# A change to a kernel

A Trainium2 kernel in Tile for eight cores. Each change is traced through the code before it is run; then its result is given, and at the end why.

## The inputs

From the reference program:

~~~python
kernel_name = 'mk_vit_tower_postln_d1_tok_img768_r4_76e0e3'
~~~

The reference program's inputs, by name, type and shape, before any split over the cores:

~~~text
x: bfloat16 [64, 3, 112, 112]
L0_tok_W: bfloat16 [192, 768]
L0_attn_w_attn: bfloat16 [192, 576]
L0_attn_b_attn: bfloat16 [576]
L0_attn_w_proj: bfloat16 [192, 192]
L0_attn_b_proj: bfloat16 [192]
L0_attn_rel_emb: bfloat16 [511, 16]
L0_ffn_Wg: bfloat16 [8, 192]
L0_ffn_bg: bfloat16 [8]
L0_ffn_Wqkv: bfloat16 [576, 192]
L0_ffn_bqkv: bfloat16 [576]
L0_ffn_Wproj: bfloat16 [192, 192]
L0_ffn_bproj: bfloat16 [192]
L0_ffn_A: bfloat16 [8, 16, 192]
L0_ffn_ba: bfloat16 [8, 16]
L0_ffn_Bm: bfloat16 [8, 576, 16]
L0_ffn_bb: bfloat16 [8, 576]
~~~

## The kernel

This version passes the check below.

~~~python
import numpy as np
import ml_dtypes
import concourse.bass as bass
import concourse.tile as tile
from concourse import mybir
from concourse.libnrt import PhysicalAddress, get_dma_mask_from_physical, logical_to_physical_core_id
BF = mybir.dt.bfloat16
F16 = mybir.dt.float16
F32 = mybir.dt.float32
ACTF = mybir.ActivationFunctionType
ALU = mybir.AluOpType
AX = mybir.AxisListType
T = 49
NP = 4
W = 64
NT = 8 * W
BIG = -1.0e30
ORDER = """
WM7 XR00 XR01 XP00 XP01 XE002 XE001 WT0 XE010 XE000 WT1 XR11 XE012 ED02 XE011 XR10 WE1:A XP11 WE0:D XP10 XE111
ED10 EM0 XE101 XE110 XE100 XE112 XE102 EM1 EE0:D EL0 QD000 Q00 EE1:A KW QD010 Q01 EL1 Qk00:A KX Qw00:A QD020
Qd00:D Q02 Qv01:A Qv00:A Qk01:D Qp00:P SA00 Qw02:A Qw01:D PC Qv02:A Qd01:D KY Qk02:D SB00 Qp01:D TM000 PCf:A
Sn00 PA Qp02:P QD030 Q03 PCe:D Sd00 Qd02:P SA01 Qv03:A PAe:D TT00 Qk03:D Qw03:D SB01 E00 Te00 Qp03:D PB Qd03:D
Sn01 Y00 PBe:A TM010 PD Sd01 Yl00 SA02 Yx00 PDe0:A SB02 Yy00 TT01 Sn02 PDe1:A Z00 Sd02 SA03 Te01 Zs00 SB03 E01
Zm00 Sn03 Y01 Zl00 TM020 Zx00 Yl01 TT02 Zh00 Yx01 Sd03 UD00 U0 Te02 E02 Yy01 Uh0:D Z01 Ul0 Y02 UD11 Zs01 Yl02
G0 Zm01 TM031 Yx02 Ga0 Zl01 Gb0 TT03 Zx01 Yy02 Gx0 Zh01 Z02 Gk0 Te03 Gr0 U1 Gw0 E03 Zs02 Uh1:A Gz0 Y03 Ul1 H0
Yl03 Zm02 G1 Hb0:D Yx03 Ha0:D Zl02 Ga1 Yy03 UD22 Zx02 Gb1 Zh02 Gx1 Z03 Gk1 U2 Gr1 Zs03 UD31 Uh2:A Gw1 Zm03 Gz1
Zl03 Ul2 H1 Zx03 Zh03 G2 Hb1:A Ha1:A Ga2 U3 Gb2 QD101 Uh3:A Q10 Gx2 Ul3 Gk2 G3 Gr2 Qk10:A QD111 Gw2 Ga3 Qv10:A
Q11 Gz2 Qd10:P Qw10:A Gb3 Qp10:D Gx3 H2 Gk3 Qk11:A Gr3 SA10 Gw3 Hb2:A Qp11:P Qd11:D Ha2:A TM100 SB10 Qv11:A Gz3
QD120 Q12 Qw11:A Sn10 H3 Qk12:A Sd10 SA11 Hb3:A SB11 Qd12:D Qp12:P Ha3:A TT10 Qw12:A Sn11 Qv12:A QD130 Q13 Te10
Sd11 SA12 Qk13:A TM110 SB12 TT11 Qv13:A Qd13:D Qw13:A Sn12 E11 Te11 E10 Y10 Qp13:D SA13 Sd12 Yl10 TM120 Y11
Yx10 SB13 TT12 Yl11 Yy10 Yx11 Sn13 Z10 Te12 E12 Yy11 Sd13 Y12 TM130 Z11 Zs10 Yl12 TT13 Zm10 Yx12 Zs11 Zl10 Yy12
Zx10 E13 Zm11 Te13 Zh10 O0 Z12 Zl11 Zs12 Y13 Zx11 Zm12 Zh11 O1 Yl13 Zl12 Yx13 Zx12 Yy13 Zh12 O2 Z13 Zs13 Zm13
Zl13 Zx13 Zh13 O3
"""
def input_shard_spec():
    return {"x": (("core_a", "core_b", "hbm"), None, None, None)}
def _consts():
    p = np.arange(128)
    ident = np.eye(128, dtype=np.float32)
    half = p // 64
    tok = p % 64
    ok = tok < T
    obd = ((half[:, None] == half[None, :]) & ok[:, None] & ok[None, :]).astype(np.float32)
    c = np.arange(32)
    obd32 = ((half[:, None] == (c // 16)[None, :]) & ok[:, None]).astype(np.float32)
    j = np.arange(T)
    i2 = ((tok[:, None] == j[None, :])).astype(np.float32)
    mask_s = np.where(j[None, :] > np.minimum(tok, T - 1)[:, None], BIG, 0.0).astype(np.float32)
    mask_t = np.where((tok[:, None] > j[None, :]) & ok[:, None], BIG, 0.0).astype(np.float32)
    slot_img = (p // 16) % 2
    sel = np.stack([(slot_img == 0), (slot_img == 1)], 1).astype(np.float32)
    mv4 = np.stack([((p // 16) % 4 == v) for v in range(4)], 1).astype(np.float32)
    parts = [("ident", ident), ("mv4", mv4), ("i2", i2), ("mask_s", mask_s), ("mask_t", mask_t), ("obd", obd),
             ("obd32", obd32), ("sel", sel)]
    offs, o = {}, 0
    for n, a in parts:
        offs[n] = (o, a.shape[1])
        o += a.shape[1]
    o += o % 2
    blob = np.zeros((128, o), np.float32)
    for n, a in parts:
        blob[:, offs[n][0]:offs[n][0] + a.shape[1]] = a
    return blob.astype(ml_dtypes.bfloat16), offs
def _ap(t, dims, offset=0):
    a = t
    return bass.AP(tensor=a.tensor, offset=a.offset + offset, ap=[list(a.ap[0])] + [list(d) for d in dims])
def kernel(tc: tile.TileContext, ins: dict, outs: list) -> None:
    nc = tc.nc
    out = outs[0]
    PE, ACT, DVE, POOL = nc.tensor, nc.scalar, nc.vector, nc.gpsimd
    blob, offs = _consts()
    cdram = nc.inline_tensor(blob, name="kconst")
    def cp(eng, o, i):
        if eng is ACT:
            ACT.copy(out=o, in_=i)
        else:
            eng.tensor_copy(out=o, in_=i)
    import contextlib
    with contextlib.ExitStack() as es:
        es.enter_context(nc.allow_low_precision("16-bit matmul operands"))
        wp = es.enter_context(tc.tile_pool(name="w", bufs=1))
        sb = es.enter_context(tc.tile_pool(name="sb", bufs=4))
        ps = es.enter_context(tc.tile_pool(name="ps", bufs=1, space=bass.MemoryType.PSUM))
        def bank(name):
            return ps.tile([128, 512], F32, tag="mm", bufs=4, name=name)
        def two(tag, name, dt=F32):
            return ps.tile([128, 2, 512 if dt is F32 else 1024], dt, tag=tag, name=name)
        ACT.preload_act_table_set("natural_log_exp_and_others")
        xs = wp.tile([84, 2, 1792], BF, name="xs")
        xv = ins["x"][:, :, :, :].flatten().rearrange("(h p f) -> p h f", h=2, p=84)
        ws = wp.tile([96, 2, 768], BF, name="ws")
        cs = wp.tile([128, blob.shape[1] - 128], BF, name="cs")
        idt = wp.tile([128, 128], BF, name="idt")
        wa = wp.tile([97, 2, 576], BF, name="wa")
        wa1 = wp.tile([97, 2, 2, 64], BF, name="wa1")
        rel = wp.tile([128, 16, 16], BF, name="rel")
        eb = [wp.tile([97, 192], BF, name=f"eb{a}") for a in range(2)]
        wqx = wp.tile([64, 9, 224], BF, name="wqx")
        las = wp.tile([128, 192], BF, name="las")
        wgs = wp.tile([8, 192], BF, name="wgs")
        bmx = wp.tile([64, 8, 9, 16], BF, name="bmx")
        bmr = wp.tile([64, 9, 96], BF, name="bmr")
        wq2 = wp.tile([128, 2, 576], BF, name="wq2")
        wg2 = wp.tile([97, 2, 136], BF, name="wg2")
        bm2 = wp.tile([104, 576], BF, name="bm2")
        wps = wp.tile([96, 2, 192], BF, name="wps")
        rv = ins["L0_attn_rel_emb"][0:T - 1, :]
        bmv = ins["L0_ffn_Bm"][:, :, :]
        SP = nc.sync
        zz = wp.tile([128, 512], BF, name="zz")
        wpj = [wp.tile([128, 2, 3, 192], BF, name=f"wpj{a}") for a in range(2)]
        DVE.memset(zz[:], 0.0)
        POOL.memset(rel[:], 0.0)
        POOL.memset(wpj[0][:], 0.0)
        SP.dma_start(out=xs[:, 0, :], in_=xv[:, 0, :])
        nc.scalar.dma_start(out=idt[:], in_=cdram[:, 0:128])
        SP.dma_start(out=ws[:], in_=ins["L0_tok_W"][:, :].rearrange("(c p) d -> p c d", p=96))
        nc.scalar.dma_start(out=xs[:, 1, :], in_=xv[:, 1, :])
        SP.dma_start(out=wa[0:96, :, :], in_=ins["L0_attn_w_attn"][:, :].rearrange("(c p) o -> p c o", p=96))
        nc.scalar.dma_start(out=wa[96:97, 0, :], in_=ins["L0_attn_b_attn"][:].unsqueeze(0))
        SP.dma_start(out=cs[:], in_=cdram[:, 128:])
        SP.dma_start(out=rel[1:T, 4:16, :],
                     in_=bass.AP(tensor=rv.tensor, offset=rv.offset, ap=[[16, T - 1], [0, 12], [1, 16]]))
        SP.dma_start(out=eb[0][96:97, :], in_=ins["L0_attn_b_proj"][:].unsqueeze(0))
        SP.dma_start(out=wqx[:, :, 0:192], in_=ins["L0_ffn_Wqkv"][:, :].rearrange("(k p) c -> p k c", p=64))
        SP.dma_start(out=las[:], in_=ins["L0_ffn_A"][:, :, :].rearrange("e r c -> (e r) c"))
        SP.dma_start(out=wgs[:], in_=ins["L0_ffn_Wg"][:, :])
        SP.dma_start(out=bmx[:].rearrange("p e k r -> p (e k) r"),
                     in_=bass.AP(tensor=bmv.tensor, offset=bmv.offset, ap=[[16, 64], [1024, 72], [1, 16]]))
        for v in range(4):
            for ii in range(2):
                r = 32 * v + 16 * ii
                SP.dma_start(out=wpj[0][r:r + 16, ii, :, :],
                             in_=ins["L0_attn_w_proj"][:, :].rearrange("(g p) c -> p g c", p=64)[16 * v:16 * v + 16, :, :])
        SP.dma_start(out=wps[:], in_=ins["L0_ffn_Wproj"][:, :].rearrange("(k p) c -> p k c", p=96))
        SP.dma_start(out=wg2[96:97, 0, 0:8], in_=ins["L0_ffn_bg"][:].unsqueeze(0))
        SP.dma_start(out=wg2[96:97, 0, 8:136], in_=ins["L0_ffn_ba"][:, :].rearrange("e r -> (e r)").unsqueeze(0))
        bq = ins["L0_ffn_bqkv"][:]
        bb = ins["L0_ffn_bb"][:, :]
        for rows, dst, src, n in ((1, wq2[96:97, 0, :], bq, 0), (8, bm2[96:104, :], bb, 576)):
            for c0, o0, step, wd in ((0, 0, 192, 128), (256, 128, 192, 64)):
                SP.dma_start(out=dst[:, c0:c0 + 2 * wd].rearrange("p (a b) -> p a b", a=2),
                             in_=bass.AP(tensor=src.tensor, offset=src.offset + o0,
                                         ap=[[n or 576, rows], [step, 2], [1, wd]]))
            SP.dma_start(out=dst[:, 384:576],
                         in_=bass.AP(tensor=src.tensor, offset=src.offset + 384, ap=[[n or 576, rows], [1, 192]]))
        SP.dma_start(out=eb[1][96:97, :], in_=ins["L0_ffn_bproj"][:].unsqueeze(0))
        def C(n, rows=128):
            o, w = offs[n]
            return cs[0:rows, o - 128:o - 128 + w]
        hT = [wp.tile([128, 2, NT], F16, name=f"hT{a}") for a in range(2)]
        hlo = [wp.tile([96, 2, NT], F16, name=f"hlo{a}") for a in range(2)]
        hwT = wp.tile([104, NT], F16, name="hwT")
        qq = [wp.tile([128, 2, 4, 2 * W], F16, name=f"qq{p}") for p in range(NP)]
        vb = [wp.tile([128, 12, 32], F16, name=f"vb{p}") for p in range(NP)]
        yT = [wp.tile([128, 168], F16, name=f"yT{p}") for p in range(NP)]
        eps = wp.tile([128, 1], F32, name="eps")
        idf = wp.tile([128, 128], F32, name="idf")
        id16 = wp.tile([128, 128], F16, name="id16")
        wT = wp.tile([128, 6, 192], BF, name="wT")
        xT = wp.tile([128, 2, 2, 3, 4 * W], BF, name="xT")
        wpp = wp.tile([96, 24, 2, 16], BF, name="wpp")
        otile = wp.tile([128, NP, 192], BF, name="otile")
        mx = wp.tile([128, 4, 2, T], F16, name="mx")
        i2x = wp.tile([128, T, 12], BF, name="i2x")
        sel32 = wp.tile([128, 2], F32, name="sel32")
        p64 = lambda v: v.rearrange("p (n t) -> p n t", t=W)[:, :, T:W]
        for p in range(NP):
            DVE.memset(vb[p][:], 0.0)
        DVE.memset(hT[0][96:97, 0, :], 1.0)
        POOL.memset(p64(hlo[0][:].rearrange("p c t -> p (c t)")), 0.0)
        POOL.memset(p64(hT[0][0:96, :, :].rearrange("p c t -> p (c t)")), 0.0)
        for p in range(NP):
            POOL.memset(p64(qq[p][:].rearrange("p g v t -> p (g v t)")), 0.0)
            POOL.memset(yT[p][:, 147:168], 0.0)
        POOL.memset(eps[:], 1e-5)
        POOL.tensor_copy(out=wa1[0:96, :, :, :],
                         in_=wa[0:96, :, 0:384].rearrange("p c (a b) -> p c a b", a=2)[:, :, :, 128:192])
        POOL.tensor_copy(out=wa1[96:97, 0, :, :],
                         in_=wa[96:97, 0, 0:384].rearrange("p (a b) -> p a b", a=2)[:, :, 128:192])
        POOL.tensor_copy(out=mx[:], in_=C("mv4").unsqueeze(2).unsqueeze(3).broadcast_to([128, 4, 2, T]))
        POOL.tensor_copy(out=i2x[:], in_=C("i2").unsqueeze(2).broadcast_to([128, T, 12]))
        POOL.tensor_copy(out=sel32[:], in_=C("sel"))
        POOL.tensor_copy(out=idf[:], in_=idt[:])
        POOL.tensor_copy(out=id16[:], in_=idt[:])
        POOL.memset(hT[1][96:97, 0, :], 1.0)
        for t in eb:
            POOL.memset(t[0:96, 96:192], 0.0)
            POOL.tensor_copy(out=t[0:96, 0:96], in_=idt[0:96, 0:96])
        def KW():
            POOL.tensor_copy(out=wqx[:, :, 192:224].rearrange("p k (e r) -> p k e r", e=2),
                             in_=bmx[:, 0:2, :, :].rearrange("p e k r -> p k e r"))
        def KX():
            POOL.tensor_copy(out=bmr[:].rearrange("p k (e r) -> p k e r", e=6),
                             in_=bmx[:, 2:8, :, :].rearrange("p e k r -> p k e r"))
        def KY():
            POOL.tensor_copy(out=wpp[:], in_=wps[:].rearrange("p k c -> p (k c)").rearrange(
                "p (n d) -> p n d", d=16).unsqueeze(2).broadcast_to([96, 24, 2, 16]))
        def toks(v, i0, n):
            return v[:, i0 * W:(i0 + n) * W].rearrange("p (i t) -> p i t", i=n)[:, :, 0:T]
        def sl(p):
            return slice(2 * p * W, (2 * p + 2) * W)
        def mm(o, lhsT, rhs, start=False, stop=False):
            PE.matmul(o, lhsT=lhsT, rhs=rhs, start=start, stop=stop, skip_group_check=True)
        def mk(n, dt=F32):
            return ps.tile([128, 512 if dt is F32 else 1024], dt, tag="mm", bufs=4, name=n)
        live = {}
        def WM(n):
            w_ps = mk("warm")
            for i in range(n):
                mm(w_ps[:], zz[:, 0:128], zz[:], True, True)
        def DU():
            WM(1)
        def XR(h, q):
            xr = live["xr", h, q] = sb.tile([84, 7, 8, 16], BF, name="xr")
            cp((DVE, ACT)[q], xr[:], xs[:, h, q * 896:q * 896 + 896].rearrange("p (y w z) -> p w y z", y=8, w=7))
        def XP(h, q):
            xr = live["xr", h, q]
            x_ps = live["x", h, q] = two(("S", "ST")[q], "xps", BF)[:, 0, :] if h else mk("xps", BF)[:]
            for w in range(7):
                PE.transpose(x_ps[:, w * 84:w * 84 + 84], xr[:, w, :, :].rearrange("p y z -> p (y z)"), idt[0:84, 0:84])
        def XE(h, q, c):
            src = _ap(live["x", h, q], [[21, 4], [1, 7], [84, 7]], offset=c * 7)
            dst = xT[:, h, q, c, :].rearrange("p (b t) -> p b t", t=W)[:, :, 0:T].rearrange("p b (y x) -> p b y x", y=7)
            cp((ACT, DVE)[q], dst, src)
        def WT(u):
            wt_ps = live["w", u] = mk("wtps", BF)[:, 0:576].rearrange("p (k c) -> p k c", k=3)
            for k in range(3):
                for c in range(2):
                    kk = u * 3 + k
                    PE.transpose(wt_ps[:, k, c * 96:(c + 1) * 96], ws[:, c, kk * 128:(kk + 1) * 128], idt[0:96, 0:96])
        def WE(u, eng):
            cp(eng, wT[:, u * 3:u * 3 + 3, :], live["w", u])
        def fill(t, n):
            for i in range(n):
                mm(t[:], zz[:, 0:128], zz[:], True, True)
        def ED(h, n):
            fill(live.setdefault(("h", h), mk("hps")), n)
        def EM(h):
            h_ps = live["h", h]
            for m in range(2):
                n = 0
                for c in range(3):
                    for q in range(2):
                        mm(h_ps[0:96, m * 196:m * 196 + 196], wT[:, c * 2 + q, m * 96:(m + 1) * 96],
                           toks(xT[:, h, q, c, :], 0, 4), n == 0 and m == 0, n == 5)
                        n += 1
        def hview(t, h):
            return t[0:96, :, 4 * h * W:4 * (h + 1) * W].rearrange("p c (i t) -> p c i t", t=W)[:, :, :, 0:T]
        def EE(h, eng):
            cp(eng, hview(hT[0], h), live["h", h][0:96, 0:392].rearrange("p (c i t) -> p c i t", c=2, t=T))
        def EL(h):
            DVE.tensor_tensor(out=hview(hlo[0], h), in0=live["h", h][0:96, 0:392].rearrange("p (c i t) -> p c i t", c=2, t=T),
                              in1=hview(hT[0], h), op=ALU.subtract)
        qdst = {0: 0, 1: 64, 3: 128, 4: 192, 2: 256, 5: 320, 6: 384, 7: 448, 8: 512}
        def PA():
            t_ps = live["pa"] = mk("wqps", BF)
            for k in range(9):
                PE.transpose(t_ps[0:96, qdst[k]:qdst[k] + 64], wqx[:, k, 0:96], idt[0:64, 0:64])
        def PAe(eng):
            cp(eng, wq2[0:96, 0, :], live["pa"][0:96, 0:576])
        def PB():
            t_ps = live["pb"] = mk("wqps", BF)
            for k in range(9):
                PE.transpose(t_ps[:, qdst[k]:qdst[k] + 64], wqx[:, k, 96:224], idt[0:64, 0:64])
        def PBe(eng):
            cp(eng, wq2[:, 1, :], live["pb"][:, 0:576])
        def PC():
            t_ps = live["pc"] = mk("bmps", BF)
            for k in range(9):
                PE.transpose(t_ps[0:96, qdst[k]:qdst[k] + 64], bmr[:, k, :], idt[0:64, 0:64])
            g = t_ps[0:96, 576:848].rearrange("p (c o) -> p c o", c=2)
            for c in range(2):
                PE.transpose(g[:, c, 8:136], las[:, c * 96:(c + 1) * 96], idt[:])
            for c in range(2):
                PE.transpose(g[:, c, 0:8], wgs[:, c * 96:(c + 1) * 96], idt[0:8, 0:8])
        def PCe(eng):
            cp(eng, wg2[0:96, :, :], live["pc"][0:96, 576:848].rearrange("p (c o) -> p c o", c=2))
        def PCf(eng):
            cp(eng, bm2[0:96, :], live["pc"][0:96, 0:576])
        def PD():
            t_ps = live["pd"] = mk("wpps", BF)
            for g in range(3):
                for k in range(2):
                    PE.transpose(t_ps[:, g * 192 + k * 96:g * 192 + (k + 1) * 96],
                                 wpp[:, k * 12 + g * 4:k * 12 + g * 4 + 4, :, :].rearrange("p n i d -> p (n i d)"),
                                 idt[0:96, 0:96])
        def PDe(ii, eng):
            src = live["pd"][:, 0:576].rearrange("p (g c) -> p g c", g=3)
            if eng is ACT:
                ACT.activation(out=wpj[1][:, ii, :, :], in_=src, func=ACTF.Copy, scale=sel32[:, ii:ii + 1])
            else:
                DVE.tensor_scalar(out=wpj[1][:, ii, :, :], in0=src, scalar1=sel32[:, ii:ii + 1], scalar2=None,
                                  op0=ALU.mult)
        qks, pts, h2s, tgs, dds, yzs = {}, {}, {}, {}, {}, {}
        def Q(a, p):
            h = hT[a]
            m_ps = live["q", p]
            t0 = toks(h[0:97, 0, :], 2 * p, 2)
            t1 = toks(h[0:(128 if a else 96), 1, :], 2 * p, 2)
            for u in range(3):
                o = m_ps[:, u * 2 * T:(u + 1) * 2 * T]
                if a:
                    mm(o, wq2[0:97, 0, u * 128:u * 128 + 128], t0, u == 0)
                    mm(o, wq2[:, 1, u * 128:u * 128 + 128], t1)
                    mm(o, bm2[:, u * 128:u * 128 + 128], toks(hwT[:], 2 * p, 2), False, True)
                else:
                    w0 = wa1[0:97, 0, :, :].rearrange("p a b -> p (a b)") if u == 2 else wa[0:97, 0, u * 192:u * 192 + 128]
                    w1 = wa1[0:96, 1, :, :].rearrange("p a b -> p (a b)") if u == 2 else wa[0:96, 1, u * 192:u * 192 + 128]
                    mm(o, w0, t0, u == 0)
                    mm(o, w1, t1, False, u == 0)
                    if u:
                        mm(o, rel[:].rearrange("p s d -> p (s d)")[:, (64 if u == 1 else 0):(192 if u == 1 else 128)],
                           idt[:, 0:T].unsqueeze(1).broadcast_to([128, 2, T]), False, True)
            v_ps = m_ps[:, 6 * T:6 * T + 192]
            if a:
                mm(v_ps, h[0:97, 0, sl(p)], wq2[0:97, 0, 384:576])
                mm(v_ps, h[:, 1, sl(p)], wq2[:, 1, 384:576])
                mm(v_ps, hwT[:, sl(p)], bm2[:, 384:576], False, True)
            else:
                mm(v_ps, h[0:97, 0, sl(p)], wa[0:97, 0, 384:576])
                mm(v_ps, h[0:96, 1, sl(p)], wa[0:96, 1, 384:576], False, True)
        def QD(a, p, n):
            live["q", p] = mk("qkv")
            fill(live["q", p], n)
        def Qk(a, p, eng):
            qk = qks[a, p] = sb.tile([128, 3, 2, T], F16, name="qk")
            cp(eng, qk[:], live["q", p][:, 0:6 * T].rearrange("p (u i t) -> p u i t", u=3, t=T))
        def Qm(eng, a, p, g, r):
            o = qq[p][128 - r:128, g, :, :].rearrange("p v (i t) -> p v i t", t=W)[:, :, :, 0:T]
            eng.tensor_tensor(out=o, in0=qks[a, p][0:r, 2 * g, :, :].unsqueeze(1).broadcast_to([r, 4, 2, T]),
                              in1=mx[0:r, :, :, :], op=ALU.mult)
        def Qd(a, p, eng):
            Qm(eng, a, p, 0, 128)
        def Qp(a, p, eng):
            Qm(eng, a, p, 1, 64)
        def Qv(a, p, eng):
            cp(eng, vb[p][0:T, :, 0:16], live["q", p][0:T, 6 * T:6 * T + 192].rearrange("p (h d) -> p h d", d=16))
        def Qw(a, p, eng):
            cp(eng, vb[p][64:64 + T, :, 16:32],
               live["q", p][64:64 + T, 6 * T:6 * T + 192].rearrange("p (h d) -> p h d", d=16))
        groups = ((64, 0, 0, 1), (64, 1, 1, 2), (0, 0, 2, 0))
        def blk(t, pos):
            b, c = pos // 2, (pos % 2) * 256
            return t[:, b, c:c + 196]
        def all3(t):
            return _ap(t[:, 0, :], [[256, 3], [1, 196]])
        def causal(t, name):
            for r0, pos in ((64, 0), (0, 2), (64, 1)):
                for ii in range(2):
                    r = slice(r0, r0 + 64)
                    mm(blk(t, pos)[64 * ii:64 * ii + 64, :], idt[r, r],
                       C(name)[r, :].unsqueeze(1).broadcast_to([64, 4, T]), pos != 1)
        def kof(a, p, r0, g, ii):
            return qks[a, p][r0:r0 + 64, 1 + g, ii, :]
        def SA(a, p):
            s_ps = live["s"] = two("S", "s_ps")
            if a == 0:
                causal(s_ps, "mask_s")
            heads(a, p, (groups[0], groups[2]))
        def SB(a, p):
            heads(a, p, (groups[1],))
        def heads(a, p, gs):
            s_ps = live["s"]
            for v in range(4):
                for r0, g, pos, grp in gs:
                    for ii in range(2):
                        mm(blk(s_ps, pos)[64 * ii:64 * ii + 64, v * T:v * T + T],
                           qq[p][r0:r0 + 64, g, v, ii * W:ii * W + W], kof(a, p, r0, g, ii),
                           a == 1 and v == 0 and pos != 1, True)
        def Sn(a, p):
            nm = live["nm", p] = sb.tile([128, 12], BF, name="nm")
            DVE.tensor_reduce(out=nm[:].rearrange("p (g v) -> p g v", g=3),
                              in_=all3(live["s"]).rearrange("p g (v j) -> p g v j", v=4),
                              axis=AX.X, op=ALU.max, negate=True)
        def Sd(a, p):
            nm = live["nm", p]
            dd = dds[a, p] = sb.tile([128, T, 12], BF, name="dd")
            DVE.tensor_tensor(out=dd[:], in0=i2x[:], in1=nm[:].unsqueeze(1).broadcast_to([128, T, 12]), op=ALU.mult)
        def TM(a, p, nd):
            t_ps = live["t"] = two("ST", "t_ps")
            for i in range(nd):
                mm(t_ps[:, 1, 256:512], zz[:, 0:128], zz[:, 0:256], True, True)
            if a == 0:
                causal(t_ps, "mask_t")
        def TT(a, p):
            t_ps = live["t"]
            for pos in (0, 1, 2):
                mm(blk(t_ps, pos), C("obd"), dds[a, p][:, :, pos * 4:pos * 4 + 4].rearrange("p i h -> p h i"),
                   a == 1 and pos != 1)
            for gs in ((groups[0], groups[2]), (groups[1],)):
                for r0, g, pos, grp in gs:
                    for ii in range(2):
                        mm(blk(t_ps, pos)[64 * ii:64 * ii + T, :], kof(a, p, r0, g, ii),
                           qq[p][r0:r0 + 64, g, :, ii * W:ii * W + T], False, True)
        def Te(a, p):
            t_ps = live["t"]
            pt = pts[a, p] = sb.tile([128, 3, 4, T], F16, name="pt")
            ACT.activation(out=pt[:].rearrange("p g v i -> p g (v i)"), in_=all3(t_ps), func=ACTF.Exp, scale=0.25)
        def E(a, p):
            yz = yzs[a, p] = mk("yz")
            z_ps = yz[:, 294:486]
            mm(z_ps, hT[a][0:97, 0, sl(p)], eb[a][:], True)
            mm(z_ps[:, 96:192], hT[a][0:96, 1, sl(p)], idt[0:96, 0:96])
            if a == 0:
                for c in range(2):
                    mm(z_ps[:, c * 96:c * 96 + 96], hlo[0][:, c, sl(p)], idt[0:96, 0:96])
        def Y(a, p):
            pt, y_ps = pts[a, p], yzs[a, p][:, 0:294]
            for r0, g, pos, grp in groups:
                for v in range(4):
                    mm(y_ps[32 * v:32 * v + 32, pos * T:pos * T + T], vb[p][:, 4 * grp + v, :], pt[:, pos, v, :],
                       False, True)
            for v in range(4):
                mm(y_ps[32 * v:32 * v + 32, 147:294], C("obd32"), pt[:, :, v, :], False, True)
        def Yl(a, p):
            rs = live["rs", p] = sb.tile([128, 147], F32, name="rs")
            ACT.activation(out=rs[:], in_=yzs[a, p][:, 147:294], func=ACTF.Ln)
        def Yx(a, p):
            rs = live["rs", p]
            ACT.activation(out=rs[:], in_=rs[:], func=ACTF.Exp, scale=-1.0)
        def Yy(a, p):
            DVE.tensor_tensor(out=yT[p][:, 0:147], in0=yzs[a, p][:, 0:147], in1=live["rs", p][:], op=ALU.mult)
        def Z(a, p):
            z_ps = yzs[a, p][:, 294:486]
            for r0, g, pos, grp in groups:
                for ii in range(2):
                    mm(z_ps[64 * ii:64 * ii + 64, :], yT[p][:, pos * T:pos * T + 64], wpj[a][:, ii, grp, :],
                       False, pos == 2)
        def Zs(a, p):
            st6 = live["st6", p] = sb.tile([128, 6], F32, name="st6")
            DVE.bn_stats(out=st6[:], in_=yzs[a, p][:, 294:486])
        def Zm(a, p):
            mv = live["mv", p] = sb.tile([128, 2], F32, name="mv")
            DVE.bn_aggr(out=mv[:], in_=live["st6", p][:])
        def Zl(a, p):
            rstd = live["rstd", p] = sb.tile([128, 1], F32, name="rstd")
            ACT.activation(out=rstd[:], in_=live["mv", p][:, 1:2], func=ACTF.Ln, bias=eps[:], scale=1.0)
        def Zx(a, p):
            rstd = live["rstd", p]
            ACT.activation(out=rstd[:], in_=rstd[:], func=ACTF.Exp, scale=-0.5)
        def Zh(a, p):
            z_ps, mv, rstd = yzs[a, p][:, 294:486], live["mv", p], live["rstd", p]
            if a == 0:
                h2 = h2s[p] = sb.tile([128, 192], F32, name="h2")
                ho = h2[:]
            else:
                ho = otile[:, p, :]
            DVE.tensor_scalar(out=ho, in0=z_ps, scalar1=mv[:, 0:1], scalar2=rstd[:], op0=ALU.subtract, op1=ALU.mult)
        def UD(p, n):
            tgs[p] = mk("tg")
            fill(tgs[p], n)
        def U(p):
            tg = tgs[p]
            x_ps = tg[0:96, 0:256].rearrange("p (c t) -> p c t", c=2)
            for c in range(2):
                PE.transpose(x_ps[:, c, :], h2s[p][:, c * 96:(c + 1) * 96], idf[:])
        def Uh(p, eng):
            cp(eng, hT[1][0:96, :, sl(p)], tgs[p][0:96, 0:256].rearrange("p (c t) -> p c t", c=2))
        def Ul(p):
            DVE.tensor_tensor(out=hlo[1][:, :, sl(p)], in0=tgs[p][0:96, 0:256].rearrange("p (c t) -> p c t", c=2),
                              in1=hT[1][0:96, :, sl(p)], op=ALU.subtract)
        def G(p):
            h = hT[1]
            g_ps = tgs[p][:, 256:392]
            mm(g_ps, h[0:97, 0, sl(p)], wg2[0:97, 0, :], True)
            mm(g_ps, h[0:96, 1, sl(p)], wg2[0:96, 1, :])
            for c in range(2):
                mm(g_ps[:, 0:8], hlo[1][:, c, sl(p)], wg2[0:96, c, 0:8], False, c == 1)
        def Ga(p):
            m8 = live["m8", p] = sb.tile([128, 8], F32, name="m8")
            DVE.max(out=m8[:], in_=tgs[p][:, 256:264])
        def Gb(p):
            lm = live["lm", p] = sb.tile([128, 8], F32, name="lm")
            DVE.tensor_scalar(out=lm[:], in0=tgs[p][:, 256:264], scalar1=live["m8", p][:, 0:1], scalar2=None,
                              op0=ALU.subtract)
        def Gx(p):
            ex = live["ex", p] = sb.tile([128, 8], F32, name="ex")
            sm = live["sm", p] = sb.tile([128, 1], F32, name="sm")
            ACT.activation(out=ex[:], in_=live["lm", p][:], func=ACTF.Exp, accum_out=sm[:])
        def Gr(p):
            ri = live["ri", p] = sb.tile([128, 1], F32, name="ri")
            DVE.reciprocal(out=ri[:], in_=live["sm", p][:])
        def Gk(p):
            mk_ = live["mk", p] = sb.tile([128, 8], F32, name="mk")
            DVE.scalar_tensor_tensor(out=mk_[:], in0=tgs[p][:, 256:264], scalar=live["m8", p][:, 1:2],
                                     in1=live["ex", p][:], op0=ALU.is_ge, op1=ALU.mult)
        def Gw(p):
            hw = dds["hw", p] = sb.tile([128, 136], F16, name="hw")
            DVE.tensor_scalar(out=hw[:, 128:136], in0=live["mk", p][:], scalar1=live["ri", p][:], scalar2=2.0,
                              op0=ALU.mult, op1=ALU.mult)
        def Gz(p):
            hw = dds["hw", p]
            DVE.tensor_tensor(out=hw[:, 0:128].rearrange("p (e r) -> p e r", r=16),
                              in0=tgs[p][:, 264:392].rearrange("p (e r) -> p e r", r=16),
                              in1=hw[:, 128:136].unsqueeze(2).broadcast_to([128, 8, 16]), op=ALU.mult)
        def H(p):
            hw = dds["hw", p]
            x16 = tgs[p][:, 0:256].bitcast(F16)
            PE.transpose(x16[96:128, 0:128], hw[:, 0:32], id16[:])
            PE.transpose(x16[0:104, 128:256], hw[:, 32:136], id16[:])
        def Ha(p, eng):
            cp(eng, hT[1][96:128, 1, sl(p)], tgs[p][:, 0:256].bitcast(F16)[96:128, 0:128])
        def Hb(p, eng):
            cp(eng, hwT[:, sl(p)], tgs[p][:, 0:256].bitcast(F16)[0:104, 128:256])
        gath = nc.dram_tensor("gath", (NP, 8, 2, T * 192), BF)
        cc = es.enter_context(tc.collective(replica_groups=[list(range(8))], shared_outs=[gath[:, :, :, :]], sems=NP))
        def O(p):
            for arm in tc.SwitchCoreId([mybir.EngineType.Pool], n=256):
                rank = arm.logical % 8
                root = logical_to_physical_core_id(arm.logical - rank, arm.node_id_4, trn_type="TRN2")
                pa = PhysicalAddress.from_phys(root, node_id=arm.node_id_4)
                if rank:
                    for ii in range(2):
                        cc.remote_dma(gath[p, rank, ii, :].rearrange("(t e) -> t e", t=T),
                                      otile[64 * ii:64 * ii + T, p, :], remote_sem=cc.sems[p], pid=pa.pnc,
                                      routing_id=pa.rid, dma_engine_mask=get_dma_mask_from_physical(arm.pa.phys, root))
                else:
                    if p == 0:
                        cc.wait_entry_barrier(synchronizes=[gath[:, :, :, :]])
                    mates = [logical_to_physical_core_id(arm.logical + r, arm.node_id_4, trn_type="TRN2")
                             for r in range(1, 8)]
                    n = 2 * sum(bin(get_dma_mask_from_physical(m, root)).count("1") for m in mates)
                    cc.wait_inc(cc.sems[p], n, acquire=[gath[p, :, :, :]])
                    g = gath[p, :, :, :]
                    o = out[:, :, :]
                    m, rn = T * 24, 2 * T * 192
                    nc.gpsimd.dma_start(
                        out=bass.AP(tensor=o.tensor, offset=o.offset + (NP + p) * rn,
                                    ap=[[m, 16], [NP * rn, 7], [1, m]]),
                        in_=bass.AP(tensor=g.tensor, offset=g.offset + rn, ap=[[m, 16], [rn, 7], [1, m]]))
            for ii in range(2):
                SP.dma_start(out=out[2 * p + ii, :, :], in_=otile[64 * ii:64 * ii + T, p, :])
        fns = dict(locals())
        with tc.manual_schedule(engines={mybir.EngineType.PE, mybir.EngineType.Activation, mybir.EngineType.DVE,
                                         mybir.EngineType.Pool}):
            for step in ORDER.split():
                name, _, eng = step.partition(":")
                fn = name.rstrip("0123456789")
                fns[fn](*(int(c) for c in name[len(fn):]), **({"eng": {"A": ACT, "D": DVE, "P": POOL}[eng]} if eng else {}))
~~~

## The check

Each version is built for the chip and then run in the instruction-level simulator with its race detector on. The run must end, and the outputs must be finite and agree with the reference within bounds. A version can fail by a data race, a semaphore race, a deadlock, NaN or inf, wrong values, a read of memory that it has not written, or a refusal by the build. The simulator fills memory that was never written with NaN and refuses most reads of bytes that still belong to an earlier tile. Tile gives a tile its slot at its first write; tiles of one tag take their slots in the order in which the code first writes them, while other ready work may be reordered; a deadlock over slots is found when the kernel is built.

## Change 1, to the kernel above

~~~diff
--- before.py
+++ after.py
@@ -20,17 +20,16 @@
 ED10 EM0 XE101 XE110 XE100 XE112 XE102 EM1 EE0:D EL0 QD000 Q00 EE1:A KW QD010 Q01 EL1 Qk00:A KX Qw00:A QD020
 Qd00:D Q02 Qv01:A Qv00:A Qk01:D Qp00:P SA00 Qw02:A Qw01:D PC Qv02:A Qd01:D KY Qk02:D SB00 Qp01:D TM000 PCf:A
 Sn00 PA Qp02:P QD030 Q03 PCe:D Sd00 Qd02:P SA01 Qv03:A PAe:D TT00 Qk03:D Qw03:D SB01 E00 Te00 Qp03:D PB Qd03:D
-Sn01 Y00 PBe:A TM010 PD Sd01 Yl00 SA02 Yx00 PDe0:A SB02 Yy00 TT01 Sn02 PDe1:A Z00 Sd02 SA03 Te01 Zs00 SB03 E01
-Zm00 Sn03 Y01 Zl00 TM020 Zx00 Yl01 TT02 Zh00 Yx01 Sd03 UD00 U0 Te02 E02 Yy01 Uh0:D Z01 Ul0 Y02 UD11 Zs01 Yl02
-G0 Zm01 TM031 Yx02 Ga0 Zl01 Gb0 TT03 Zx01 Yy02 Gx0 Zh01 Z02 Gk0 Te03 Gr0 U1 Gw0 E03 Zs02 Uh1:A Gz0 Y03 Ul1 H0
-Yl03 Zm02 G1 Hb0:D Yx03 Ha0:D Zl02 Ga1 Yy03 UD22 Zx02 Gb1 Zh02 Gx1 Z03 Gk1 U2 Gr1 Zs03 UD31 Uh2:A Gw1 Zm03 Gz1
-Zl03 Ul2 H1 Zx03 Zh03 G2 Hb1:A Ha1:A Ga2 U3 Gb2 QD101 Uh3:A Q10 Gx2 Ul3 Gk2 G3 Gr2 Qk10:A QD111 Gw2 Ga3 Qv10:A
-Q11 Gz2 Qd10:P Qw10:A Gb3 Qp10:D Gx3 H2 Gk3 Qk11:A Gr3 SA10 Gw3 Hb2:A Qp11:P Qd11:D Ha2:A TM100 SB10 Qv11:A Gz3
-QD120 Q12 Qw11:A Sn10 H3 Qk12:A Sd10 SA11 Hb3:A SB11 Qd12:D Qp12:P Ha3:A TT10 Qw12:A Sn11 Qv12:A QD130 Q13 Te10
-Sd11 SA12 Qk13:A TM110 SB12 TT11 Qv13:A Qd13:D Qw13:A Sn12 E11 Te11 E10 Y10 Qp13:D SA13 Sd12 Yl10 TM120 Y11
-Yx10 SB13 TT12 Yl11 Yy10 Yx11 Sn13 Z10 Te12 E12 Yy11 Sd13 Y12 TM130 Z11 Zs10 Yl12 TT13 Zm10 Yx12 Zs11 Zl10 Yy12
-Zx10 E13 Zm11 Te13 Zh10 O0 Z12 Zl11 Zs12 Y13 Zx11 Zm12 Zh11 O1 Yl13 Zl12 Yx13 Zx12 Yy13 Zh12 O2 Z13 Zs13 Zm13
-Zl13 Zx13 Zh13 O3
+Sn01 Y00 PBe:A TM010 PD Sd01 SA02 Yr00 PDe0:A SB02 Yy00 TT01 Sn02 PDe1:A Z00 Sd02 SA03 Te01 Zs00 SB03 E01 Zm00
+Sn03 Y01 TM020 Zx00 TT02 Zh00 Yr01 Sd03 UD00 U0 Te02 E02 Yy01 Uh0:D Z01 Ul0 Y02 UD11 Zs01 G0 Zm01 TM031 Yr02
+Ga0 Gb0 TT03 Zx01 Yy02 Gx0 Zh01 Z02 Gk0 Te03 Gr0 U1 Gw0 E03 Zs02 Uh1:A Gz0 Y03 Ul1 H0 Zm02 G1 Hb0:D Yr03 Ha0:D
+Ga1 Yy03 UD22 Zx02 Gb1 Zh02 Gx1 Z03 Gk1 U2 Gr1 Zs03 UD31 Uh2:A Gw1 Zm03 Gz1 Ul2 H1 Zx03 Zh03 G2 Hb1:A Ha1:A Ga2
+U3 Gb2 QD101 Uh3:A Q10 Gx2 Ul3 Gk2 G3 Gr2 Qk10:A QD111 Gw2 Ga3 Qv10:A Q11 Gz2 Qd10:P Qw10:A Gb3 Qp10:D Gx3 H2
+Gk3 Qk11:A Gr3 SA10 Gw3 Hb2:A Qp11:P Qd11:D Ha2:A TM100 SB10 Qv11:A Gz3 QD120 Q12 Qw11:A Sn10 H3 Qk12:A Sd10
+SA11 Hb3:A SB11 Qd12:D Qp12:P Ha3:A TT10 Qw12:A Sn11 Qv12:A QD130 Q13 Te10 Sd11 SA12 Qk13:A TM110 SB12 TT11
+Qv13:A Qd13:D Qw13:A Sn12 E11 Te11 E10 Y10 Qp13:D SA13 Sd12 TM120 Y11 Yr10 SB13 TT12 Yy10 Yr11 Sn13 Z10 Te12
+E12 Yy11 Sd13 Y12 TM130 Z11 Zs10 TT13 Zm10 Yr12 Zs11 Yy12 Zx10 E13 Zm11 Te13 Zh10 O0 Z12 Zs12 Y13 Zx11 Zm12
+Zh11 O1 Yr13 Zx12 Yy13 Zh12 O2 Z13 Zs13 Zm13 Zx13 Zh13 O3
 """
 def input_shard_spec():
     return {"x": (("core_a", "core_b", "hbm"), None, None, None)}
@@ -383,16 +382,15 @@
                 mm(t_ps[:, 1, 256:512], zz[:, 0:128], zz[:, 0:256], True, True)
             if a == 0:
                 causal(t_ps, "mask_t")
-        def TT(a, p):
-            t_ps = live["t"]
-            for pos in (0, 1, 2):
-                mm(blk(t_ps, pos), C("obd"), dds[a, p][:, :, pos * 4:pos * 4 + 4].rearrange("p i h -> p h i"),
-                   a == 1 and pos != 1)
             for gs in ((groups[0], groups[2]), (groups[1],)):
                 for r0, g, pos, grp in gs:
                     for ii in range(2):
                         mm(blk(t_ps, pos)[64 * ii:64 * ii + T, :], kof(a, p, r0, g, ii),
-                           qq[p][r0:r0 + 64, g, :, ii * W:ii * W + T], False, True)
+                           qq[p][r0:r0 + 64, g, :, ii * W:ii * W + T], a == 1 and pos != 1)
+        def TT(a, p):
+            t_ps = live["t"]
+            for pos in (0, 1, 2):
+                mm(blk(t_ps, pos), C("obd"), dds[a, p][:, :, pos * 4:pos * 4 + 4].rearrange("p i h -> p h i"), False, True)
         def Te(a, p):
             t_ps = live["t"]
             pt = pts[a, p] = sb.tile([128, 3, 4, T], F16, name="pt")
@@ -413,12 +411,9 @@
                        False, True)
             for v in range(4):
                 mm(y_ps[32 * v:32 * v + 32, 147:294], C("obd32"), pt[:, :, v, :], False, True)
-        def Yl(a, p):
+        def Yr(a, p):
             rs = live["rs", p] = sb.tile([128, 147], F32, name="rs")
-            ACT.activation(out=rs[:], in_=yzs[a, p][:, 147:294], func=ACTF.Ln)
-        def Yx(a, p):
-            rs = live["rs", p]
-            ACT.activation(out=rs[:], in_=rs[:], func=ACTF.Exp, scale=-1.0)
+            DVE.reciprocal(out=rs[:], in_=yzs[a, p][:, 147:294])
         def Yy(a, p):
             DVE.tensor_tensor(out=yT[p][:, 0:147], in0=yzs[a, p][:, 0:147], in1=live["rs", p][:], op=ALU.mult)
         def Z(a, p):
@@ -433,11 +428,10 @@
         def Zm(a, p):
             mv = live["mv", p] = sb.tile([128, 2], F32, name="mv")
             DVE.bn_aggr(out=mv[:], in_=live["st6", p][:])
-        def Zl(a, p):
+        def Zx(a, p):
             rstd = live["rstd", p] = sb.tile([128, 1], F32, name="rstd")
-            ACT.activation(out=rstd[:], in_=live["mv", p][:, 1:2], func=ACTF.Ln, bias=eps[:], scale=1.0)
-        def Zx(a, p):
-            rstd = live["rstd", p]
+            var = live["mv", p][:, 1:2]
+            ACT.activation(out=rstd[:], in_=var, func=ACTF.Ln, bias=eps[:], scale=1.0)
             ACT.activation(out=rstd[:], in_=rstd[:], func=ACTF.Exp, scale=-0.5)
         def Zh(a, p):
             z_ps, mv, rstd = yzs[a, p][:, 294:486], live["mv", p], live["rstd", p]
~~~

### Trace

1. The hunks, in the diff's order.
 - `ORDER`: every `Yl`/`Yx` pair becomes one `Yr`, and every `Zl` goes, leaving `Zx`. The other steps keep their relative order.
 - `TM`: takes the six key-query matmuls from `TT`, with start `a == 1 and pos != 1`. PSUM tag "ST", two banks, one buffer.
 - `TT`: keeps only the three `C("obd")` matmuls, now start False, stop True.
 - `Yr`: replaces the `Ln`/`Exp` pair with `DVE.reciprocal` from the yz bank into tag "rs", `[128,147]` F32.
 - `Zx`: creates `rstd` and runs both `Ln` and `Exp`.

2. Does every renamed step find its producer? `Yr00` follows `Y00`, `Yr01` follows `Y01`, `Yr02` follows `Y02`, `Yr03` follows `Y03`. In the second layer `Y11 Yr10` comes after `Y10`, `Yr11` after `Y11`, `Yr12` after `Y12`, `Yr13` after `Y13`. Each `Yy` stands after its `Yr`. `Zx00` follows `Zm00`, `Zx11` follows `Zm11`, and `Zx13` follows `Zm13`; each `Zh` follows its `Zx`. No `Yl`, `Yx` or `Zl` remains in `ORDER`, so `fns[fn]` resolves every name.

3. Does `TM` now read `qks[a, p]` or `qq[p]` before they are written? `TM000` stands after `Qk00:A`, `Qd00:D` and `Qp00:P`. `TM010` follows `Qk01`, `Qd01`, `Qp01`; `TM020` follows `Qp02:P`; `TM031` follows `Qp03:D` and `Qd03:D`. `TM100` follows `Qd10:P` and `Qp10:D`; `TM110` follows `Qp11:P` and `Qd11:D`; `TM120` follows `Qp12:P`; `TM130` follows `Qp13:D`. All operands precede their reader in trace order, and Tile makes the semaphores.

4. The "ST" slot has one buffer. Each new `TM` must follow the last reader of the previous tile, `Te`. `Te00` stands before `Y00` and `TM010`; `Te01` before `TM020`; `Te02` before `TM031`; `Te03` before `TM100`; `Te10` before `TM110`; `Te11` before `TM120`; `Te12` before `TM130`. `live["t"]` is also paired properly: `TM000..TT00`, `TM031..TT03`, `TM110..TT11`, `TM130..TT13`, with no other `TM` between.

5. The four "mm" slots. Late tiles in order: E00, PB, PD, E01, UD00, E02, UD11, E03, UD22, UD31, QD10, QD11, QD12, QD13, E11, E10, E12, E13. UD00 needs a free slot: `PBe:A`, `PDe1:A` and `Zh00` precede `UD00`. E03 needs E01: `Zh01` precedes `E03`. UD22 needs UD00: `Ha0:D` precedes it. UD31 needs E02: `Zh02` precedes. QD10 needs UD11 or E03 finished: `Zh03` and `Ha1:A` precede. QD11 needs E03: `Zh03` precedes. QD12 and QD13 each need a free slot: `Ha2:A` and `Ha3:A` precede. The last E tiles need the QKV tiles, whose copies precede. Every dependency points backward in `ORDER`, so no cycle over slots appears.

6. Written-bits for `a == 0`. `causal` writes 64 rows per half, so all 128 rows; pos 0 and pos 2 start banks 0 and 1, and pos 1 overwrites on cleared bits in bank 0, columns 256 to 451. The key-query matmuls then add with start False on rows 0..48 and 64..112, and `obd` adds on all 128. Addition commutes, nothing clears in between, and the optional `TM031` filler starts bank 1 before `causal`. The masks are -1e30 in fp32, so adding scores beside one still ends in exp 0.

7. Written-bits for `a == 1`. The first matmul is pos 0, ii 0, start True, rows 0..48, bank 0; then ii 1, rows 64..112. pos 2 does the same in bank 1. pos 1 then writes bank 0 without start, on cleared bits, overwriting. No later start hits either bank, so no partial sum is lost on live rows.

8. What of rows 49..63 and 113..127? Formerly `obd` covered them first with start. Now their first write in this tile is the `obd` matmul without start. The Trainium skill's PSUM page says that a 49-row write clears bits up to row 64, but also sets the bits of its columns for the whole quadrant with the data untouched, so `obd` adds onto stale data there. `obd` has `ok[None, :]`, so it adds 0 to what the slot held.

9. What did the slot hold? The preceding tile is `a == 0`, p = 3: `causal` wrote these rows with `mask_t`, which is 0 for tok >= 49 through `ok[:, None]`, and `obd` added 0. So rows 49..63 are 0 at `TM100` and remain 0 in p = 1, 2, 3. If the bits are instead followed per element, the rows are overwritten by 0. Either way `Te` gets exp(0) = 1.

10. Does that reach an output? `Y` contracts `pt` with `vb[p]`, whose rows 49..63 and 113..127 stay at the memset 0.0 because `Qv` writes 0:T and `Qw` 64:64+T, and with `obd32`, which has `ok[:, None]`. The finite padding is multiplied by 0. `Te`'s own read is of bytes that `obd` wrote in this tile. The remaining doubt is whether the simulator counts an implicit accumulate on those rows as a read of an earlier tile's bytes; no printed line decides it.

11. Row tiles and banks. Bank 0 receives only the 64-based row tile (pos 0, pos 1) and bank 1 only the 0-based (pos 2) from the small matmuls, so no two different row tiles meet in one bank. `obd` uses all rows and formerly stood between the same sets.

12. `DVE.reciprocal` reads one PSUM tensor and writes fp32 SBUF, which VectorE may do. The sums cover positive exponentials that `Ln` accepted. "rs" is one write, no longer in place. `Yy` still has one PSUM input, with `rs` in SBUF. `Zx` has an ACT write followed by an ACT read of `rstd`, which Tile tracks; both functions lie in the preloaded set.

13. Weighing: orders, slots, operands and live values hold. The riskiest access is the `obd` add on padding rows in the second layer; the stale zeros and the zeroed `vb` and `obd32` rows close its values, leaving only a possible refusal. The forecast is a pass, with a read of an earlier tile's bytes as the chief alternative.

Verdict before the run: it passes the check (chance of passing: 62 in 100).

### Result

The version read memory that it had not written, or went out of bounds.

~~~text
concourse.bass_interp.WorkerFailure: Worker process crashed during simulation: 1 (exit code 1), 2 (exit code 1), 3 (exit code 1), 4 (exit code 1), 5 (exit code 1), 6 (exit code 1), 7 (exit code 1), 8 (exit code 1)
Worker 1 raised RuntimeError: Attempt to read data for psum tensor t_ps_976 (id: 37) accessed memory that's potentially conflicting with
- t_ps_744 (line 86, id: 30)
(The other workers' errors are in this exception's `raised`, and on stderr.)
~~~

## Trying a fix

Steps 8 and 10 found it: `t_ps_976` is likely `TM100`'s tile, `t_ps_744` its predecessor in tag "ST", and the read is `obd`'s add on rows 49..63 and 113..127. The repair writes all 128 rows before the key-query matmuls; zeros in `TM` keep these early.

~~~diff
--- before.py
+++ after.py
@@ -383,9 +383,12 @@
             if a == 0:
                 causal(t_ps, "mask_t")
+            else:
+                for pos in (0, 1, 2):
+                    mm(blk(t_ps, pos), zz[:, 0:128], zz[:, 0:196], pos != 1)
             for gs in ((groups[0], groups[2]), (groups[1],)):
                 for r0, g, pos, grp in gs:
                     for ii in range(2):
                         mm(blk(t_ps, pos)[64 * ii:64 * ii + T, :], kof(a, p, r0, g, ii),
-                           qq[p][r0:r0 + 64, g, :, ii * W:ii * W + T], a == 1 and pos != 1)
+                           qq[p][r0:r0 + 64, g, :, ii * W:ii * W + T], False)
         def TT(a, p):
             t_ps = live["t"]
~~~

With `a == 1` the zero matmuls now write all 128 rows of the three blocks: pos 0 and 2 start their banks, and pos 1 overwrites on cleared bits. Every later matmul adds to this tile's own bytes, and no later start clears a sum. No slot or operand is added. The remaining risk is a second fault in the second layer that the crash hid, such as a race or wrong values; that weighs little against a pass. Chance of passing: 88 in 100.

The patched version passed the check.

The pass confirms the cause: the zero matmuls make every row of the three blocks this tile's own before the partial writes. Counting PSUM tiles from 1 along `ORDER` bears out the "likely" for `TM100` (37) and gives `TM031` (30). The patch cures the fault and keeps the early key-query matmuls, at three more matmuls in each second-layer `TM`. The patched version was not run on a chip.

## Why change 1 failed

The check's rule decides: the simulator refuses most reads of bytes that still belong to an earlier tile, and an add reads its destination. Before the change `obd` came first in the second layer, with start for `pos` 0 and 2.

On a chip the sum would stand here: the preceding tile left zeros in those rows, and zeroed rows of `vb` and `obd32` discard them (not run).

The trace in hindsight. Step 10 went wrong. Step 8 had already established that "`obd` adds onto stale data there". Step 10 then asked whether an accumulate counts as a read of an earlier tile's bytes and left it with "no printed line decides it".

The check, as given, refuses stale bytes by owner, not by value. An add needs the old value, so harmless zeros could not excuse it. Steps 9 and 10 showed at most that the numbers would be right, and step 13 let that outweigh the refusal.

The printed slice ending at `64 * ii + T`, beside the full-height `blk(t_ps, pos)` with start False and `causal` guarded by `a == 0`, showed it beforehand. The conclusions of steps 2 to 5 on order and slots hold on recount, as does step 7 for live rows. The patched version leaves order and slots as they were; in the second layer its zero matmuls take over the starts that step 7 describes.

To carry over. When a starting PSUM matmul is moved behind others, compare the rows each one writes. A later full-height accumulate over rows the earlier ones left out, within a quadrant they touched and at columns they wrote, reads the slot's previous tile even if the values there are zero.
